# A change to a kernel

A Trainium2 kernel in raw Bass for eight cores. Each change is traced through the code before it is run; then its result is given, and at the end why.

## The inputs

From the reference program:

~~~python
kernel_name = 'mk_decoder_postln_d2_seqx_r8_44b737'
~~~

The reference program's inputs, by name, type and shape, before any split over the cores:

~~~text
x: float32 [32, 64, 256]
ctx_1024: float32 [32, 64, 128]
mask_BxS2_bf1: bool [32, 64]
L0_attn_Wq: float32 [256, 256]
L0_attn_Wk: float32 [16, 256]
L0_attn_Wv: float32 [16, 256]
L0_attn_Wo: float32 [256, 256]
L0_xattn_Wq: float32 [256, 2048]
L0_xattn_Wk: float32 [128, 2048]
L0_xattn_Wv: float32 [128, 2048]
L0_xattn_Wo: float32 [2048, 256]
L0_xattn_gq: float32 [128]
L0_xattn_gk: float32 [128]
L0_ffn_w_gate: int8 [256, 1024]
L0_ffn_w_up: int8 [256, 1024]
L0_ffn_w_down: int8 [1024, 256]
L0_ffn_s_gate: float32 [1024]
L0_ffn_s_up: float32 [1024]
L0_ffn_s_down: float32 [256]
L1_attn_Wq_c: float32 [256, 64]
L1_attn_Wq_up: float32 [64, 2048]
L1_attn_Wk: float32 [256, 128]
L1_attn_Wv: float32 [256, 128]
L1_attn_W_comp: float32 [4096, 128]
L1_attn_q_norm_w: float32 [128]
L1_attn_k_norm_w: float32 [128]
L1_attn_sink: float32 [16]
L1_attn_Wg: float32 [4, 512, 256]
L1_attn_Wo: float32 [1024, 256]
L1_xattn_Wq: float32 [256, 2048]
L1_xattn_Wk: float32 [128, 1024]
L1_xattn_Wv: float32 [128, 1024]
L1_xattn_Wo: float32 [2048, 256]
L1_ffn_wq_gate: int32 [704, 256]
L1_ffn_s_gate: float32 [704]
L1_ffn_wq_up: int32 [704, 256]
L1_ffn_s_up: float32 [704]
L1_ffn_wq_down: int32 [256, 704]
L1_ffn_s_down: float32 [256]
~~~

## The kernel

This version passes the check below. Parts that the changes do not touch are left out, as marked.

~~~python
from contextlib import ExitStack
import concourse.bass as bass
from concourse import mybir
F32 = mybir.dt.float32
BF16 = mybir.dt.bfloat16
F32R = mybir.dt.float32r
I32 = mybir.dt.int32
I8 = mybir.dt.int8
U8 = mybir.dt.uint8
ALU = mybir.AluOpType
ACT = mybir.ActivationFunctionType
AX = mybir.AxisListType
NCORES = 8
P = 128
B, T, D = 32, 64, 256
CB = B // NCORES
CN = CB * T
NT = CN // P
KD = D // P
H, HD = 16, 128
NP = H // 2
NU = H // 4
# ... lines 23 to 29 left out
FF1N = 704
FF1P = 6 * P
KEY_BANK = {("kt0", 2): 4, ("kt0", 3): 5, ("kt0", 6): 4, ("kt0", 7): 5}
def step_order():
# ... lines 34 to 40 stand in the diff
    behind = [("v1", 4, 0), ("va", 0), ("v1", 4, 1), ("v1", 5, 0), ("vt1", 3), ("v1", 5, 1)] + valued1(3)
    rest = [("k1", i) for i in range(4)] + [("q1", i) for i in range(NP)]
    steps, uses, at = early + late + rope + behind + rest, {}, {}
    fixed = dict(KEY_BANK)
    fixed.update((("w0", u, l), l) for u in range(NU) for l in both)
    fixed.update((("q0", i), i % 2) for i in range(NP))
# ... lines 47 to 49 left out
    fixed.update(zip(behind, (1, 0, 7, 1, 0, 7, 1, 0, 1, 7)))
    for n, name in enumerate(steps):
        b = fixed[name] if name in fixed else (0, 1, 7)[n % 3] if n < len(early) else n % 2
        uses[b] = uses.get(b, 0) + 1
# ... lines 54 to 59 stand in the diff
        self.eng, self.sem, self.n = eng, sem, 0
    def count(self, ins):
        ins.then_inc(self.sem, 1)
        self.n += 1
        return self.n
    def then(self, ins):
        self.eng.wait_ge(self.sem, self.count(ins))
def build(nc, a, out):
    ctx = ExitStack()
    step_no = {name: n for name, (n, _, _) in STEP_AT.items()}
    with ctx:
        def sb(name, shape, dt=F32):
            return ctx.enter_context(nc.sbuf_tensor(name, shape, dt))
        def sem(name):
            return ctx.enter_context(nc.semaphore(name))
# ... lines 75 to 95 left out
        X = sb("X", [P, NT, D])
        first = sb("first", [P, 800])
        early = sb("early", [P, 456])
        late = sb("late", [P, 828])
        Y = sb("Y", [P, NT, D])
        VT = sb("VT", [P, 2, 2 * CN])
        Eflat = sb("E", [P, 2 * 8 * W1])
        PT = sb("PT", [P, 1024])
# ... lines 104 to 123 left out
        bst = sb("bst", [P, NT, 6])
        mv = sb("mv", [P, NT, 2])
        std, rstd = sb("std", [P, NT]), sb("rstd", [P, NT])
        cks = sb("cks", [16, 4])
        eps = sb("eps", [P, 4])
        eps5, eps6, eps6b, minus128 = (eps[:, i:i + 1] for i in range(4))
        ps = ctx.enter_context(nc.psum_tensor("ps", [P, 8, 512], F32))
        XT, a0k_w, a0v_w = view(first, 0, KD, CN), view(first, 512, KD, P), view(first, 768, KD, 16)
        ident, causal, headmask, ctxT = view(early, 0, P), view(early, P, T), view(early, 192, 8), view(early, 200, CN)
# ... lines 133 to 146 left out
        VO = S3[:].rearrange("p (q b n) -> p q b n", b=CB, n=D)
# ... lines 148 to 152 left out
        wg_w, wo_w = view(S6, 0, H, D), view(S6, 4096, 8, D)
# ... lines 154 to 173 left out
        PTx = PT[:].rearrange("p (s q t m) -> p s q t m", s=2, q=2, t=NT)
# ... lines 175 to 178 left out
        x_hi, x_lo = (r[:, 0:KD * CN].rearrange("p (k n) -> p k n", k=KD) for r in (HI, LO))
        f1_raw = [f1_f32[:, 1408 * j:1408 * (j + 1)].rearrange("p (k n) -> p k n", n=FF1N) for j in range(2)]
        f1_parts = ((f1d, f1_f32[:, 2816:4096].rearrange("p (j n) -> p j n", n=D), slice(0, P), (slice(0, 5), slice(None))),
                    (f1d, f1_tail[0:64], slice(0, 64), (5, slice(None))),
                    (f1g, f1_raw[0], slice(0, P), (slice(None), slice(0, FF1N))),
                    (f1u, f1_raw[1], slice(0, P), (slice(None), slice(0, FF1N))))
        h_hi, h_lo = (r[:, KD * CN:2 * KD * CN].rearrange("p (k n) -> p k n", k=2) for r in (HI, LO))
        (d_x, d_first, d_early, d_a0, d_a0o, d_xv, d_xq, d_const, d_f0, d_l1, d_l1o, d_up, d_comp, d_x1, d_kw, d_x1q, d_f1, d_ck, d_out) = (
            sem("d_" + n) for n in ("x", "first", "early", "a0", "a0o", "xv", "xq", "const", "f0", "l1", "l1o", "up", "comp", "x1", "kw",
                                    "x1q", "f1", "ck", "out"))
        d_xk, d_xo = [sem(f"d_xk{i}") for i in range(2)], [sem(f"d_xo{i}") for i in range(2)]
        v_own, a_own, g_own = sem("v_own"), sem("a_own"), sem("g_own")
# ... lines 191 to 197 stand in the diff
            sem("a0_" + n) for n in ("w", "qmm", "kmm", "vmm", "q", "k", "vbd", "kbd"))
        k_sq, k_red, k_ln, k_rs, k_norm = (sem("k_" + n) for n in ("sq", "red", "ln", "rs", "norm"))
        q_sq, q_sum, r_ln, r_row, r_T, r_rq, r_scale = (sem(n) for n in ("q_sq", "q_sum", "r_ln", "r_row", "r_T", "r_rq", "r_scale"))
        rope_done, plain_done, rot_read = sem("rope_done"), sem("plain_done"), sem("rot_read")
        f0_cvt, f1_cvt, f1_hi, f1_int = (sem(n) for n in ("f0_cvt", "f1_cvt", "f1_hi", "f1_int"))
        q1_whi, q1_wlo, q1_xhi, q1_xlo = (sem("q1_" + n) for n in ("whi", "wlo", "xhi", "xlo"))
        g_mm, g_cp = sem("g_mm"), sem("g_cp")
        f_xhi, f_xlo, f_mm, f_silu, f_hid, f_hhi, f_hlo, f_down = (
            [sem(f"f{i}_{n}") for i in range(2)] for n in ("xhi", "xlo", "mm", "silu", "hid", "hhi", "hlo", "down"))
        (l_qcmm, l_qc, l_kmm, l_kcp, l_ckmm, l_cksum, l_ksq, l_ksum, l_kln, l_krs, l_keys, l_ckss, l_ckln, l_ckrs, l_ckv, l_ckT) = (
            sem("l_" + n) for n in ("qcmm", "qc", "kmm", "kcp", "ckmm", "cksum", "ksq", "ksum", "kln", "krs", "keys", "ckss", "ckln",
# ... lines 209 to 211 left out
        def unit(n, *more):
            U = Unit()
            U.s_done, U.s_free, U.exp, U.p_ready, U.t_done, U.pt_ready, U.o_done = (
                sem(f"{n}_{w}") for w in ("s_done", "s_free", "exp", "p_ready", "t_done", "pt_ready", "o_done"))
            return U, [sem(f"{n}_{w}") for w in more]
        U0, (U0.v_done, U0.ot_v) = unit("sa0", "v_done", "ot_v")
        U1, (U1.z_ready,) = unit("xa0", "z_ready")
        U3, (U3.tanh, U3.cz, U3.cexp, U3.v_done, U3.ot_a, U3.ot_v) = unit("sa1", "tanh", "cz", "cexp", "v_done", "ot_a", "ot_v")
        U4, _ = unit("xa1")
# ... lines 221 to 224 left out
        def bank(i, n=512):
            return ps[:, i, 0:n]
        def step_bank(*step):
            return STEP_AT[step][1]
        def wait_copied(eng, *step):
# ... lines 230 to 235 stand in the diff
        def _(sp):
            def load(dst, src, s):
                sp.dma_start(dst, src).then_inc(s, 16)
            load(first[:], a["first"], d_first)
# ... lines 240 to 245 left out
            for half in range(2):
                load(view(S1, 4096 + 2048 * half, 2048), a["x0_o"][:, 2048 * half:2048 * half + 2048], d_xo[half])
# ... lines 248 to 257 left out
            sp.wait_ge(y_done, 1)
            load(view(S6, 0, 6144), a["l1_o"], d_l1o)
            sp.wait_ge(step_mm, step_no["q0", NP - 1] + 1)
# ... lines 261 to 263 left out
            sp.wait_ge(y_done, 3)
# ... lines 265 to 268 left out
            sp.wait_ge(step_mm, step_no["v1", NP - 1, 1] + 1)
# ... lines 270 to 272 left out
            for n, t in enumerate((1, 0)):
                sp.wait_ge(ln_done, NT * 5 + n + 1)
                sp.dma_start(out[t], X[:, t, :]).then_inc(d_out, 16)
# ... lines 276 to 279 left out
        def _(g):
# ... lines 281 to 297 left out
            for i in range(8):
# ... lines 299 to 301 left out
                g.tensor_tensor(ksq[:, i, :], raw, raw, ALU.mult).then_inc(k_sq, 1)
# ... lines 303 to 307 left out
            for i in range(8):
                t, q = i % 2, i // 2
                raw = kraw[:, t, 4 * q:4 * q + 4, :]
                g.tensor_tensor(raw, raw, krs0[:, t, 4 * q:4 * q + 4].unsqueeze(2).broadcast_to([P, 4, HD]),
                                ALU.mult).then_inc(k_norm, 1)
            for c in range(NU):
                cut = slice(512 * c, 512 * c + 512)
                g.wait_ge(q1_whi, c + 1)
                g.tensor_tensor(x1q_lo[:, :, cut], x1q_w[:, :, cut], x1q_hi[:, :, cut].bitcast(F32), ALU.subtract).then_inc(q1_wlo, 1)
            for n, (w, src, p, at) in enumerate(f1_parts):
                g.wait_ge(f1_hi, n + 1)
                lo, hi = w[1][(p,) + at], w[0][(p,) + at].bitcast(F32)
                if n >= 2:
                    for k in range(KD):
                        g.tensor_tensor(lo[:, k], src[:, k], hi[:, k], ALU.subtract).then_inc(f1_cvt, 1)
                elif n == 0:
                    for k in range(0, 5, 2):
                        g.tensor_tensor(lo[:, k:min(k + 2, 5)], src[:, k:min(k + 2, 5)], hi[:, k:min(k + 2, 5)], ALU.subtract).then_inc(f1_cvt, 1)
                else:
                    g.tensor_tensor(lo, src, hi, ALU.subtract).then_inc(f1_cvt, 1)
            for w in f1g + f1u:
                g.tensor_scalar(w[:, :, FF1N:FF1P], ones[:].rearrange("p (k n) -> p k n", k=KD), 0.0, None, ALU.mult).then_inc(f1_cvt, 1)
            g.wait_ge(y_read, 7)
            g.tensor_tensor(Y[:, 0, :], Y[:, 0, :], X[:, 0, :], ALU.add).then_inc(y_sum, 1)
        @block.tensor
        def _(pe):
            mm = pe.matmul
            issued = []
            def step(*name):
                n = len(issued)
                assert STEPS[n] == name, (STEPS[n], name)
                issued.append(name)
                _, b, use = STEP_AT[name]
# ... lines 341 to 348 stand in the diff
                last.then_inc(xt_psum, 1)
            def cross_keys0(i):
                t, q = i % 2, i // 2
# ... lines 352 to 356 left out
                mm(bank(b), ctxT[:, t * P:(t + 1) * P], xk_w[:, q * 512:(q + 1) * 512], start=True, stop=True).then_inc(step_mm, 1)
            def cross_keysT0(i):
                b = step("kt0", i)
                pe.wait_ge(k_norm, 2 * (i // 2) + 2)
                for l in range(2):
                    for t in range(NT):
                        last = pe.transpose(ps[:, b, l * CN + t * P:l * CN + (t + 1) * P], kraw[:, t, 2 * i + l, :], ident)
                last.then_inc(step_mm, 1)
# ... lines 365 to 369 left out
            def values_out(vo, p, half, o_w, slot, shared):
                b = step(vo, p, half)
                wait_copied(pe, "vt" + vo[1], slot)
                for j in range(2):
                    for l in range(2):
                        s = 2 * half + j
                        x = VT[:, slot % 2, (p % 2 if shared else l) * CN + s * T:(p % 2 if shared else l) * CN + (s + 1) * T]
                        last = mm(ps[64 * l:64 * l + 64, b, j * D:(j + 1) * D], x, o_w[:, 2 * p + l, :], start=True, stop=True,
                                  skip_group_check=True)
                last.then_inc(step_mm, 1)
            def values0(i):
# ... lines 381 to 385 left out
                for l in range(2):
                    last = mm(ps[:, at, l * D:(l + 1) * D], xv_w[:, 2 * i + l, :], xo_w[:, 2 * i + l, :], start=True, stop=True,
                              skip_group_check=True)
# ... lines 389 to 396 left out
            def keys1(i):
                b = step("k1", i)
                for l in range(2):
                    last = mm(ps[:, b, l * CN:(l + 1) * CN], x1k_w[:, 2 * i + l, :], ctxT, start=True, stop=True, skip_group_check=True)
                last.then_inc(step_mm, 1)
            def queries(name, i, w, between=None):
                b = step(name, i)
                for l in range(2):
# ... lines 405 to 407 left out
                    for k in range(KD):
                        last = mm(ps[:, b, l * CN:(l + 1) * CN], w[:, k, h * HD:(h + 1) * HD], XT[:, k, :], start=k == 0, stop=k == 1,
                                  skip_group_check=True)
                last.then_inc(step_mm, 1)
            def square_sums(u):
                first, last_, b = ((0, 1, scale_bank(0)), (2, 3, scale_bank(1)))[u // 2]
                pe.wait_ge(q_sq, 2 * u + 2)
                for g in range(4):
                    last = mm(ps[32 * g:32 * g + 32, b, 0:CN], pick[:, 32 - u:64 - u], SQ[:, u % 2, g, :], start=u == first, stop=u == last_,
                              skip_group_check=True)
# ... lines 418 to 435 left out
            def score(U, u, b, w, keys, masked=False):
# ... lines 437 to 449 left out
                last.then_inc(U.s_done, 1)
            def turn_pairs(U, u):
                pe.wait_ge(U.p_ready, u + 1)
# ... lines 453 to 457 left out
                last.then_inc(U.t_done, 1)
            def weigh0(u):
                pe.wait_ge(U1.pt_ready, u + 1)
# ... lines 461 to 463 left out
                for t in range(NT):
                    for j in range(2):
                        for l in range(2):
                            rows = slice(64 * l, 64 * l + 64)
                            o = ps[:, at[l], :].rearrange("p (q t j m) -> p q t j m", q=2, t=NT, j=2)[:, :, t, j, :]
                            last = mm(o, ctxk[rows, 2 * t + j, :], PTx[rows, u % 2, :, t, j * T:(j + 1) * T], start=True, stop=True,
                                      skip_group_check=True)
                            if (t, j) == (1, 1):
                                last.then_inc(step_mm, 1)
            def project0(u):
                for l in range(2):
                    wait_copied(pe, "w0", u, l)
                if u == 0:
                    pe.wait_ge(y_read, 2)
                for l in range(2):
                    for q in range(2):
                        for t in range(NT):
                            last = mm(Yp[:, t, :], OTx[:, u % 2, l, q, t * P:(t + 1) * P], vo_w[:, 4 * u + 2 * q + l, :],
# ... lines 482 to 498 stand in the diff
            last.then_inc(a0_kmm, 1)
            for b in range(CB):
                for j in range(2):
                    for k in range(KD):
                        last = mm(ps[64 * j:64 * j + 64, 3, b * 32 + 16 * j:b * 32 + 16 * j + 16], XT[:, k, b * T:(b + 1) * T],
                                  a0v_w[:, k, :], start=k == 0, stop=k == 1, skip_group_check=True)
            last.then_inc(a0_vmm, 1)
            def score0(u):
# ... lines 507 to 512 left out
                if u >= 2:
                    pe.wait_ge(U0.s_free, u - 1)
# ... lines 515 to 518 left out
                last.then_inc(U0.s_done, 1)
# ... lines 520 to 522 left out
            for i in range(2):
                for k in range(KD):
                    last = mm(ps[:, 5, i * CN:(i + 1) * CN], a0q_w[:, k, i * P:(i + 1) * P], XT[:, k, :], start=k == 0, stop=k == 1,
                              skip_group_check=True)
# ... lines 527 to 535 left out
            def turn0(u):
                pe.wait_ge(U0.p_ready, u + 1)
                for m in range(4):
                    last = pe.transpose(ps[:, 3, m * P:(m + 1) * P], e0[:, u % 2, m * P:(m + 1) * P], ident)
                last.then_inc(U0.t_done, 1)
# ... lines 541 to 546 stand in the diff
                                  start=True, stop=True, skip_group_check=True)
                last.then_inc(U0.v_done, 1)
            def project0_self(u):
                t, hf = divmod(u, 2)
# ... lines 551 to 556 stand in the diff
            turn0(0)
            values0(2)
            weigh0_self(0)
            score0(2)
# ... lines 561 to 563 left out
            weigh0_self(1)
            score0(3)
            values0(4)
            turn0(2)
            project0_self(1)
            values0(5)
            weigh0_self(2)
# ... lines 571 to 586 stand in the diff
                for i in (2 * u, 2 * u + 1):
                    wait_copied(pe, "kt0", i)
                    wait_copied(pe, "q0", i)
                if u >= 2:
                    pe.wait_ge(U1.s_free, u - 1)
# ... lines 592 to 599 stand in the diff
                    square_sums(i // 2 - 1)
                if i == 3:
                    score1(0)
                if i == 4:
# ... lines 604 to 629 left out
            def ffn(i, weights):
                L = (2, 5)[i]
# ... lines 632 to 636 left out
                for j in range(nj + 2):
# ... lines 638 to 648 left out
                    if j >= 2:
# ... lines 650 to 655 left out
                        for t, n in by_tile if i == 1 and q == nj - 1 else by_part:
# ... lines 657 to 659 left out
                            last = mm(Yp5[t] if i == 1 else Yp[:, t, :], h[0:m, q % 2, t * P:(t + 1) * P], w[2][0:m, q, :],
                                      start=n == 0 and q == 0 and (t == 0 or i == 1), stop=n == len(downs) - 1 and q == nj - 1,
                                      skip_group_check=True)
# ... lines 663 to 730 left out
            mm(ps[:, 2, 0:CN], ones[:], l1k, start=True, stop=True).then_inc(l_ksum, 1)
# ... lines 732 to 738 left out
            pe.transpose(ps[:, 2, CN:CN + 16], ckv, ident[0:16, 0:16]).then_inc(l_ckT, 1)
# ... lines 740 to 749 left out
            def group_product(u):
                pe.wait_ge(U3.ot_v, u + 1)
                pe.wait_ge(U3.ot_a, u + 1)
# ... lines 753 to 758 left out
                for half in range(KD):
                    for h in range(4):
                        last = mm(ps[:, 7, half * CN:(half + 1) * CN], wg_w[:, 4 * u + h, half * P:(half + 1) * P], OTu[:, u % 2, :, h, :],
                                  start=h == 0, stop=h == 3, skip_group_check=True)
                last.then_inc(g_mm, 1)
            def project(u):
# ... lines 765 to 775 stand in the diff
            values_out("v1", 5, 1, x1o_w, 2, True)
            for u in range(NU):
                pe.wait_ge(U3.p_ready, u + 1)
                for q in range(2):
                    for t in range(NT):
                        for l in range(2):
                            last = pe.transpose(ps[0:W1, 4 + q, (t * 2 + l) * P:(t * 2 + l + 1) * P], E[:, u % 2, (q * NT + t) * 2 + l, :], ident)
                last.then_inc(U3.t_done, 1)
# ... lines 784 to 788 left out
                pe.wait_ge(U3.pt_ready, u + 1)
# ... lines 790 to 794 left out
                for t in range(NT):
                    for j in range(2):
                        o = bank(t).rearrange("p (q l m) -> p q l m", q=2, l=2)[:, :, :, j * T:(j + 1) * T]
                        last = mm(o, vals[0:W1, 2 * t + j, :], PTl[0:W1, :, t, :, j * T:(j + 1) * T], start=True, stop=True,
                                  skip_group_check=True)
                last.then_inc(U3.v_done, 1)
                if u + 2 < NU:
                    score3(u + 2)
                if u >= 1:
                    project(u - 1)
# ... lines 805 to 813 stand in the diff
                for i in (2 * u, 2 * u + 1):
                    wait_copied(pe, "q1", i)
                if u >= 2:
                    pe.wait_ge(U4.s_free, u - 1)
                score(U4, u, 4 + u % 2, T, lambda h, s: kT1[:, h // 2, s * T:(s + 1) * T], masked=True)
            for i in range(NP):
# ... lines 820 to 824 left out
                for l in range(2):
                    h = 2 * i + l
                    for n, (w, x) in enumerate(((x1q_hi, x_hi), (x1q_lo, x_hi), (x1q_hi, x_lo))):
                        if x is x_lo and h == 0:
                            pe.wait_ge(q1_xlo, 1)
                        for k in range(KD):
                            last = mm(ps[:, b, l * CN:(l + 1) * CN], w[:, k, h * HD:(h + 1) * HD], x[:, k, :], start=n == 0 and k == 0,
                                      stop=n == 2 and k == 1, skip_group_check=True)
# ... lines 833 to 837 left out
                if i == 6:
                    turn_pairs(U4, 0)
                    score4(2)
            for u in range(1, NU):
# ... lines 842 to 852 stand in the diff
            assert len(issued) == len(STEPS)
        @block.scalar
        def _(act):
            act_ = act.activation
            def step_copy(dst, step):
                n, b, _ = STEP_AT[step]
                act.wait_ge(step_mm, n + 1)
                act_(dst, bank(b), ACT.Copy).then_inc(step_free[b], 1)
            def xt_copy(n):
# ... lines 862 to 871 stand in the diff
                act.wait_ge(q_sum, (NU // 2, NU)[n])
                act_(rrows[n], ps[:, scale_bank(n), 0:CN], ACT.Ln, scale=scale, bias=bias).then_inc(r_ln, 1)
                act.wait_ge(r_ln, n + 1)
                act_(rrows[n], rrows[n], ACT.Exp, scale=-0.5).then_inc(r_row, 1)
            def turned_scales():
# ... lines 877 to 879 left out
                act_(rq[:], rq[:], ACT.Ln, bias=eps6b).then_inc(r_ln, 1)
                act.wait_ge(r_ln, 3)
                act_(rq[:], rq[:], ACT.Exp, scale=-0.5).then_inc(r_scale, 1)
            act.preload_act_table_set("natural_log_exp_and_others")
            def exp0(u):
                act.wait_ge(U0.s_free, u + 1)
                act_(e0[:, u % 2, :], e0[:, u % 2, :], ACT.Exp, scale=0.25).then_inc(U0.exp, 1)
# ... lines 887 to 892 left out
            act_(q0T.rearrange("p a n -> p (a n)"), bank(5), ACT.Copy).then_inc(a0_q, 1)
# ... lines 894 to 899 left out
            def turned0(u):
                act.wait_ge(U0.t_done, u + 1)
                if u >= 1:
                    act.wait_ge(U0.v_done, u)
                act_(PT0, bank(3), ACT.Copy).then_inc(U0.pt_ready, 1)
# ... lines 905 to 915 left out
            act_(kss[:], kss[:], ACT.Ln, scale=1.0 / HD, bias=eps5).then_inc(k_ln, 1)
            act.wait_ge(k_ln, 1)
            act_(krs0[:], kss[:], ACT.Exp, scale=-0.5).then_inc(k_rs, 1)
            act.wait_ge(d_const, N_CONST)
            act_(gqk_c, gq_c, ACT.Copy, scale=gk_c).then_inc(gains, 1)
            act_(qkw_c, qw_c, ACT.Copy, scale=kw_c).then_inc(gains, 1)
# ... lines 922 to 924 left out
            turned0(3)
            def turned_keys(i):
                n, b, _ = STEP_AT["kt0", i]
# ... lines 928 to 936 stand in the diff
                wait_copied(act, "q0", i)
                if u >= 2:
                    act.wait_ge(q_sum, u - 1)
                act_(SQ[:, u % 2, 2 * half:2 * half + 2, :], qT[:, 2 * i:2 * i + 2, :], ACT.Square).then_inc(q_sq, 1)
            def exp_pairs(U, u):
                act.wait_ge(U.z_ready if U is U1 else U.s_free, u + 1)
                act_(E64[:, u % 2], E64[:, u % 2], ACT.Exp, scale=HD ** -0.5).then_inc(U.exp, 1)
            def turned_pairs(U, u):
                act.wait_ge(U.t_done, u + 1)
                if u >= 2 and U is U1:
                    act.wait_ge(step_mm, step_no["w0", u - 2, 1] + 1)
                elif u >= 2:
                    act.wait_ge(U.o_done, u - 1)
                act_(PTx[:, u % 2].rearrange("p q t m -> p (q t m)"), bank(2 + u % 2), ACT.Copy).then_inc(U.pt_ready, 1)
# ... lines 951 to 958 left out
            last_n, last_b, _ = STEP_AT["q0", NP - 1]
            act.wait_ge(step_mm, last_n + 1)
            act.wait_ge(q_sum, NU - 2)
            act_(SQ[:, 1, 2:4, :].rearrange("p h n -> p (h n)"), bank(last_b), ACT.Square).then_inc(q_sq, 1)
# ... lines 963 to 966 left out
            def weighed(u):
                if u >= 2:
                    act.wait_ge(U1.o_done, u - 1)
# ... lines 970 to 1019 left out
            def plain_copy(u):
                n, b, _ = STEP_AT["qn", u]
# ... lines 1022 to 1028 left out
            def turned_squares(u):
                _, b, _ = STEP_AT["qr", u]
# ... lines 1031 to 1054 left out
            def exp3(u, beside=None):
# ... lines 1056 to 1059 left out
                for q in range(2):
                    for l in range(2):
                        h = 4 * u + 2 * q + l
                        x = E[:, u % 2, 4 * q:4 * q + 4, 0:T].rearrange("p (t l) k -> p l t k", l=2)[:, l]
                        act_(x, x, ACT.Exp, scale=50.0, bias=sinkneg[:, h:h + 1]).then_inc(U3.exp, 1)
                if beside:
                    beside()
                act.wait_ge(U3.cz, u + 1)
                act_(cb[:, u % 2], cb[:, u % 2], ACT.Exp).then_inc(U3.cexp, 1)
# ... lines 1069 to 1074 left out
            for u in range(NU):
                act.wait_ge(U3.t_done, u + 1)
                if u >= 1:
                    act.wait_ge(U3.v_done, u)
                act_(PT[0:W1, :].rearrange("p (q m) -> p q m", q=2), ps[0:W1, 4:6, :], ACT.Copy).then_inc(U3.pt_ready, 1)
# ... lines 1080 to 1083 left out
                act.wait_ge(U3.v_done, u + 1)
                if u >= 2:
                    act.wait_ge(U3.o_done, u - 1)
                act_(OTu[:, u % 2, 1].rearrange("p h m -> p (h m)"), bank(1), ACT.Copy).then_inc(U3.ot_a, 1)
                if u + 2 < NU:
                    exp3(u + 2)
                if u == 0:
                    act.wait_ge(d_x1q, 16)
                    act.wait_ge(rope_done, NP)
                    act.wait_ge(d_ck, 16 * CB)
                cut = slice(512 * u, 512 * u + 512)
                act_(x1q_hi[:, :, cut], x1q_w[:, :, cut], ACT.Copy).then_inc(q1_whi, 1)
                if u == 2:
                    act.wait_ge(d_f1, 32)
                for c in ((), (), (0, 1), (2, 3))[u]:
                    part = f1_f32[:, 1024 * c:1024 * c + 1024]
# ... lines 1100 to 1111 stand in the diff
                w, src, p, at = f1_parts[n]
                act_(w[0][(p,) + at], src, ACT.Copy).then_inc(f1_hi, 1)
            for i in range(NP):
                step_copy(qT[:, 2 * i:2 * i + 2, :].rearrange("p h n -> p (h n)"), ("q1", i))
                if i in (1, 2):
                    ffn1_high(i - 1)
                if i in (3, 5):
                    exp_pairs(U4, i // 2 - 1)
                if i == 6:
                    turned_pairs(U4, 0)
            for u in range(NU):
                if u >= 1:
                    turned_pairs(U4, u)
# ... lines 1125 to 1142 stand in the diff
                else:
                    tt(Y[:], Yp, scale_row.unsqueeze(1).broadcast_to([P, NT, D]), ALU.mult).then_inc(y_read, 1)
                v.wait_ge(y_read, L + 2)
                if scale_row is not None:
                    order.then(tt(Y[:], Y[:], X[:], ALU.add))
                for t in range(NT):
                    stats = v.bn_stats(bst[:, t, :], Y[:, t, :])
                order.then(stats)
# ... lines 1151 to 1162 stand in the diff
                v.wait_ge(step_mm, step_no[step] + 1)
                return step_bank(*step)
            def values_copy(vo, p, half):
                b = step_wait((vo, p, half))
                v.tensor_copy(VO[:, p, 2 * half:2 * half + 2, :].rearrange("p b n -> p (b n)"), bank(b)).then_inc(step_free[b], 1)
            v.memset(minus128, -128.0)
            v.memset(eps5, 1e-5).then_inc(y_read, 1)
# ... lines 1170 to 1172 left out
            order.then(v.tensor_copy(identb[:], ident))
            v.tensor_copy(causalb[:], causal.unsqueeze(1).broadcast_to([P, 8, T])).then_inc(const_v, 1)
            v.wait_ge(a0_kmm, 1)
            v.tensor_copy(k0T, bank(2, CN)).then_inc(a0_k, 1)
# ... lines 1177 to 1184 left out
            def raw_keys(i):
                t, q = i % 2, i // 2
                b = step_wait(("k0", i))
                v.tensor_copy(kraw[:, t, 4 * q:4 * q + 4, :].rearrange("p h n -> p (h n)"), bank(b)).then_inc(step_free[b], 1)
            def key_sums(i):
                t, q = i % 2, i // 2
                v.wait_ge(k_sq, i + 1)
                red(kss[:, t, 4 * q:4 * q + 4], ksq[:, i, :].rearrange("p (h n) -> p h n", n=HD), AX.X, ALU.add).then_inc(k_red, 1)
            def front0(u):
                e = e0[:, u % 2, :].rearrange("p (h k) -> p h k", k=T)
                s = bank(4 + u % 2).rearrange("p (h k) -> p h k", k=T)
                v.wait_ge(U0.s_done, u + 1)
                if u >= 1:
                    v.wait_ge(U0.s_free, u)
                order.then(red(mx[:], s, AX.X, ALU.max))
                if u >= 2:
                    v.wait_ge(U0.t_done, u - 1)
                tt(e, s, over(mx[:], T), ALU.subtract).then_inc(U0.s_free, 1)
# ... lines 1203 to 1217 left out
            def divide0(u):
                e = e0[:, u % 2, :].rearrange("p (h k) -> p h k", k=T)
                v.wait_ge(U0.exp, u + 1)
                order.then(red(sm[:], e, AX.X, ALU.add))
                order.then(v.reciprocal(rs[:], sm[:]))
                tt(e, e, over(rs[:], T), ALU.mult).then_inc(U0.p_ready, 1)
# ... lines 1224 to 1228 left out
            tt(a0q_w[:, 0:KD, :], a0q_w[:, 0:KD, :], a0q_w[:, KD:2 * KD, :], ALU.add).then_inc(a0_w, 1)
# ... lines 1230 to 1238 left out
            def weighed0(u):
                v.wait_ge(U0.v_done, u + 1)
                if u >= 2:
                    v.wait_ge(U0.o_done, u - 1)
                v.tensor_copy(OT0[:, u % 2, :], bank(2, P)).then_inc(U0.ot_v, 1)
# ... lines 1244 to 1248 left out
            key_sums(6)
            divide0(2)
            weighed0(1)
            front0(3)
# ... lines 1253 to 1268 stand in the diff
                if u >= 1:
                    v.wait_ge(U.s_free, u)
                order.then(red(mx[:], s, AX.X, ALU.max))
                if beside:
                    beside()
                if u >= 2:
                    v.wait_ge(U.t_done, u - 1)
                return tt(e, s, over(mx[:], T), ALU.subtract)
            def softmax_scale(U, u):
                v.wait_ge(U.s_free, u + 1)
                tt(E64[:, u % 2], E64[:, u % 2], over(rq[:, u, :], T), ALU.mult).then_inc(U.z_ready, 1)
            def softmax_divide(U, u, masked=False):
                e = E64[:, u % 2]
                v.wait_ge(U.exp, u + 1)
# ... lines 1283 to 1287 left out
                tt(e, e, over(rs[:], T), ALU.mult).then_inc(U.p_ready, 1)
# ... lines 1289 to 1298 left out
            def turned_sums():
                v.wait_ge(r_T, 3)
                for t in range(NT):
                    parts = ps[:, scale_bank(2), t * P:(t + 1) * P].rearrange("p (i l q r) -> p r q l i", i=2, l=2, q=2)[:, 0:NU]
                    added = red(rq[:].rearrange("p u (q t l) -> p u q t l", q=2, t=NT)[:, :, :, t, :], parts, AX.X, ALU.add)
                    if t == 0:
                        order.then(added)
                added.then_inc(r_rq, 1)
                v.wait_ge(r_scale, 1)
# ... lines 1308 to 1315 stand in the diff
                    sinks()
                if i in (3, 4):
                    softmax_max(U1, i - 3).then_inc(U1.s_free, 1)
# ... lines 1319 to 1326 left out
            softmax_max(U1, 3, beside=lambda: query_scales(1)).then_inc(U1.s_free, 1)
# ... lines 1328 to 1333 left out
            def ffn(i, su, xt_no):
# ... lines 1335 to 1337 left out
                tt(x_lo.rearrange("p k n -> p (k n)"), bank(7), x_hi.rearrange("p k n -> p (k n)").bitcast(F32),
                   ALU.subtract).then_inc(f_xlo[i], 1)
                for j in range(nj + 1):
                    if j < nj:
                        m = sizes[j]
                        v.wait_ge(f_silu[i], j + 1)
                        v.scalar_tensor_tensor(out=silu_b[0:m, j % 2, :], in0=ps[0:m, 4 + j % 2, 0:CN], scalar=su[0:m, j:j + 1],
                                               in1=silu_b[0:m, j % 2, :], op0=ALU.mult, op1=ALU.mult).then_inc(f_hid[i], 1)
                    if j >= 1:
                        m = sizes[j - 1]
                        v.wait_ge(f_hhi[i], j)
                        tt(h_lo[0:m, (j - 1) % 2, :], silu_b[0:m, (j - 1) % 2, :], h_hi[0:m, (j - 1) % 2, :].bitcast(F32),
                           ALU.subtract).then_inc(f_hlo[i], 1)
# ... lines 1351 to 1379 left out
            for g in range(1, 4):
                add = tt(ckt, ckt, ps[32 * g:32 * g + 16, 5, 0:HD], ALU.add)
# ... lines 1382 to 1422 left out
            def back3(u):
# ... lines 1424 to 1427 left out
                v.wait_ge(U3.cexp, u + 1)
                csummed = order.count(red(csum[:], c, AX.X, ALU.add))
                v.wait_ge(v_own, summed)
                added = order.count(tt(sm[:], sm[:], sinkexp8[:, u, :], ALU.add))
                v.wait_ge(v_own, csummed)
                cinverse = order.count(v.reciprocal(cinv[:], csum[:]))
                v.wait_ge(v_own, added)
                inverse = order.count(v.reciprocal(rs[:], sm[:]))
                v.wait_ge(v_own, cinverse)
                tt(e[:, :, T:W1], c[:, :, 0:NB], over(cinv[:], NB), ALU.mult)
                v.wait_ge(v_own, inverse)
                tt(sw, sw, over(rs[:], T), ALU.mult).then_inc(U3.p_ready, 1)
            def group_copy(u):
                v.wait_ge(g_mm, u + 1)
                if u >= 2:
                    v.wait_ge(U3.o_done, u - 1)
                v.tensor_copy(VT[:, u % 2, :], bank(7)).then_inc(g_cp, 1)
# ... lines 1445 to 1463 left out
                    front3(u + 2)
                    compressed3(u + 2)
            group_copy(NU - 1)
# ... lines 1467 to 1473 stand in the diff
                softmax_max(U4, u).then_inc(U4.s_free, 1)
            for u in range(2):
                softmax_divide(U4, u, masked=True)
# ... lines 1477 to 1498 stand in the diff
    pos = np.arange(T, dtype=f)
    tok = np.arange(P) % T
    key = np.arange(T)
# ... lines 1502 to 1504 left out
    part = np.arange(D) % 16
# ... lines 1506 to 1590 left out
~~~

## The check

Each version is built for the chip and then run in the instruction-level simulator with its race detector on. The run must end, and the outputs must be finite and agree with the reference within bounds. A version can fail by a data race, a semaphore race, a deadlock, NaN or inf, wrong values, a read of memory that it has not written, or a refusal by the build. The simulator fills memory that was never written with NaN and refuses most reads of bytes that still belong to an earlier tile.

## Change 1, to the kernel above

~~~diff
--- before.py
+++ after.py
@@ -34,7 +34,7 @@
     both = (0, 1)
     early = [("k0", i) for i in range(8)] + [("va0", i) for i in range(8)] + [("kt0", 0), ("kt0", 1)]
     turned1, valued1 = (lambda g: [("vt1", g)]), (lambda g: [("v1", p, j) for p in (2 * g, 2 * g + 1) for j in both])
-    late = [("kt0", i) for i in range(2, 7)] + [("q0", 0), ("kt0", 7)] + [("q0", i) for i in range(1, NP)]
+    late = [("kt0", i) for i in range(2, 6)] + [("q0", 0), ("kt0", 6), ("q0", 1), ("kt0", 7)] + [("q0", i) for i in range(2, NP)]
     weighed = lambda u: [("w0", u, l) for l in both]
     late += weighed(0) + turned1(0) + weighed(1) + turned1(1) + weighed(2) + weighed(3) + valued1(0) + turned1(2) + valued1(1)
     rope = [(name, u) for u in range(NU) for name in ("qr", "qp", "qn")]
@@ -54,6 +54,8 @@
         at[name] = (n, b, uses[b])
     return steps, at
 STEPS, STEP_AT = step_order()
+BY_TILE = (0, 3, 4, 5)
+NORMS = [sum(NT if n in BY_TILE else 1 for n in range(L)) for L in range(6)]
 LAST_V1 = {b: max((n for n in STEPS if n[0] == "v1" and STEP_AT[n][1] == b), key=STEPS.index) for b in (0, 1, 7)}
 class Order:
     def __init__(self, eng, sem):
@@ -191,7 +193,8 @@
         d_ctxk, gains = sem("d_ctxk"), sem("gains")
         const_v, const_g, const_a = sem("const_v"), sem("const_g"), sem("const_a")
         step_mm, step_free = sem("step_mm"), {b: sem(f"step_free{b}") for b in (0, 1, 3, 4, 5, 7)}
-        y_sum = sem("y_sum")
+        y_sum, y0_read = sem("y_sum"), sem("y0_read")
+        y3_done, y4_done = sem("y3_done"), sem("y4_done")
         xt_psum, xt_ready = sem("xt_psum"), sem("xt_ready")
         y_done, y_read, ln_var, ln_log, ln_std, ln_done = (sem(n) for n in ("y_done", "y_read", "ln_var", "ln_log", "ln_std", "ln_done"))
         a0_w, a0_qmm, a0_kmm, a0_vmm, a0_q, a0_k, a0_vbd, a0_kbd = (
@@ -230,6 +233,7 @@
             _, b, use = STEP_AT[step]
             eng.wait_ge(step_free[b], use)
         Yp = ps[:, 6, :].rearrange("p (t n) -> p t n", n=D)
+        Y3p, Y4p = ps[:, 2, 0:D], ps[:, 0, 0:D]
         Yp5 = [ps[:, 6, 0:D], ps[:, 1, 0:D]]
         block = ctx.enter_context(nc.Block())
         @block.sync
@@ -341,8 +345,10 @@
                 if use >= 2:
                     pe.wait_ge(step_free[b], use - 1)
                 return b
-            def transposes(L):
+            def transposes(L, between=None):
                 for t in range(NT):
+                    if t == 1 and between:
+                        between()
                     pe.wait_ge(ln_done, NT * (L - 1) + t + 1)
                     for k in range(KD):
                         last = pe.transpose(ps[:, 7, k * CN + t * P:k * CN + (t + 1) * P], X[:, t, k * P:(k + 1) * P], ident)
@@ -482,17 +488,27 @@
                                       start=u == 0 and l == 0 and q == 0 and t == 0, stop=u == NU - 1 and l == 1 and q == 1,
                                       skip_group_check=True)
                 last.then_inc(y_done if u == NU - 1 else U1.o_done, 1)
-            def weigh_pairs(U, L, u):
-                pe.wait_ge(U.pt_ready, u + 1)
+            def weigh4(u):
+                pe.wait_ge(U4.pt_ready, u + 1)
                 if u == 0:
-                    pe.wait_ge(y_read, L + 1)
+                    pe.wait_ge(y_read, 5)
                 for q in range(2):
                     for t in range(NT):
                         for j in range(2):
                             last = mm(ps[64 * j:64 * j + 64, 6, t * D:(t + 1) * D], PTx[:, u % 2, q, t, j * T:(j + 1) * T],
-                                      VO[:, 2 * u + q, 2 * t + j, :], start=u == 0 and q == 0 and t == 0, stop=u == NU - 1 and q == 1,
+                                      VO[:, 2 * u + q, 2 * t + j, :], start=u == 0 and q == 0 and t == 0, stop=u == 1 and q == 1 and t == 1,
                                       skip_group_check=True)
-                last.then_inc(y_done if u == NU - 1 else U.o_done, 1)
+                last.then_inc(U4.o_done, 1)
+            def weigh4_last():
+                for t in range(NT):
+                    for u in (2, 3):
+                        pe.wait_ge(U4.pt_ready, u + 1)
+                        for q in range(2):
+                            for j in range(2):
+                                rows = slice(64 * j, 64 * j + 64)
+                                last = mm((Yp[rows, 0, :], Y4p[rows])[t], PTx[:, u % 2, q, t, j * T:(j + 1) * T], VO[:, 2 * u + q, 2 * t + j, :],
+                                          start=t == 1 and u == 2 and q == 0, stop=u == 3 and q == 1, skip_group_check=True)
+                    last.then_inc((y4_done, y_done)[t], 1)
             pe.wait_ge(d_first, 16)
             for k in range(KD):
                 last = mm(ps[:, 2, 0:CN], a0k_w[:, k, :], XT[:, k, :], start=k == 0, stop=k == 1)
@@ -541,6 +557,8 @@
             def weigh0_self(u):
                 t = u // 2
                 pe.wait_ge(U0.pt_ready, u + 1)
+                if u == 3:
+                    pe.wait_ge(U0.ot_v, 3)
                 for m in range(4):
                     for j in range(2):
                         last = mm(ps[32 * m:32 * m + 32, 2, j * T:(j + 1) * T], v0bd[:, 2 * t + j, :], PT0[:, m * P + j * T:m * P + (j + 1) * T],
@@ -551,6 +569,8 @@
                 pe.wait_ge(U0.ot_v, u + 1)
                 if u == 0:
                     pe.wait_ge(d_a0o, 16)
+                if u == 2:
+                    pe.wait_ge(y0_read, 1)
                 last = mm(Yp[:, t, :], OT0[:, u % 2, :], a0o_w[:, hf, :], start=u == 0, stop=hf == 1, skip_group_check=True)
                 last.then_inc(y_done if u == 3 else U0.o_done, 1)
             pe.wait_ge(a0_vbd, 1)
@@ -571,16 +591,16 @@
             values0(6)
             values0(7)
             turn0(3)
+            cross_keysT0(0)
+            weigh0_self(3)
             project0_self(2)
-            weigh0_self(3)
-            for i in range(2):
-                cross_keysT0(i)
+            cross_keysT0(1)
             project0_self(3)
-            for i in range(2, 6):
+            for i in range(2, 4):
                 cross_keysT0(i)
             wait_copied(pe, *max((n for n in STEPS[:STEPS.index(("q0", 0))] if step_bank(*n) == 7), key=STEPS.index))
-            transposes(1)
-            cross_keysT0(6)
+            transposes(1, lambda: cross_keysT0(4))
+            cross_keysT0(5)
             pe.wait_ge(xt_ready, 1)
             pe.wait_ge(d_xq, 16)
             def score1(u):
@@ -592,8 +612,8 @@
                 score(U1, u, 4 + u % 2, T, lambda h, s: kT0[:, h, s * T:(s + 1) * T])
             for i in range(NP):
                 queries("q0", i, xq_w, (lambda: query_scales(0)) if i == 5 else None)
-                if i == 0:
-                    cross_keysT0(7)
+                if i < 2:
+                    cross_keysT0(6 + i)
                 if i == 1:
                     pe.wait_ge(const_g, 3)
                 if i >= 2 and i % 2 == 0:
@@ -765,11 +785,18 @@
                 pe.wait_ge(g_cp, u + 1)
                 if u == 0:
                     pe.wait_ge(y_read, 4)
+                if u == NU - 1:
+                    for t in range(NT):
+                        for half in range(KD):
+                            last = mm((Yp[:, 0, :], Y3p)[t], VT[:, u % 2, half * CN + t * P:half * CN + (t + 1) * P],
+                                      wo_w[:, KD * u + half, :], start=t == 1 and half == 0, stop=half == KD - 1, skip_group_check=True)
+                        last.then_inc((y3_done, y_done)[t], 1)
+                    return
                 for half in range(KD):
                     for t in range(NT):
                         last = mm(Yp[:, t, :], VT[:, u % 2, half * CN + t * P:half * CN + (t + 1) * P], wo_w[:, KD * u + half, :],
-                                  start=u == 0 and half == 0 and t == 0, stop=u == NU - 1 and half == KD - 1, skip_group_check=True)
-                last.then_inc(y_done if u == NU - 1 else U3.o_done, 1)
+                                  start=u == 0 and half == 0 and t == 0, stop=u == NU - 2 and half == KD - 1 and t == 1, skip_group_check=True)
+                last.then_inc(U3.o_done, 1)
             values_out("v1", 4, 1, x1o_w, 2, True)
             values_out("v1", 5, 0, x1o_w, 2, True)
             turned1(3)
@@ -805,9 +832,10 @@
             group_product(NU - 1)
             keys1(0)
             project(NU - 1)
-            for i in range(1, 4):
+            for i in range(1, 3):
                 keys1(i)
             transposes(4)
+            keys1(3)
             def score4(u):
                 if u == 0:
                     wait_copied(pe, "k1", 3)
@@ -842,11 +870,13 @@
                 turn_pairs(U4, u)
                 if u == 1:
                     score4(3)
-                weigh_pairs(U4, 4, u - 1)
-            weigh_pairs(U4, 4, NU - 1)
-            for _ in range(3):
-                mm(bank(0), ident, VO[:, 0, 0:2, :].rearrange("p b n -> p (b n)"), start=True, stop=True)
-            transposes(5)
+                if u < 3:
+                    weigh4(u - 1)
+            weigh4_last()
+            def unread(n):
+                for _ in range(n):
+                    mm(bank(1), ident, VO[:, 0, 0:2, :].rearrange("p b n -> p (b n)"), start=True, stop=True)
+            transposes(5, lambda: unread(1))
             pe.wait_ge(f1_hi, 4)
             pe.wait_ge(f1_cvt, 12)
             ffn(1, [(f1g[s], f1u[s], f1d[s]) for s in range(2)])
@@ -862,10 +892,15 @@
                 act.wait_ge(xt_psum, n)
                 act_(XT.rearrange("p k n -> p (k n)"), bank(7), ACT.Copy).then_inc(xt_ready, 1)
             def ln_rstd(L):
-                act.wait_ge(ln_var, L + 1)
+                act.wait_ge(ln_var, NORMS[L] + 1)
                 act_(std[:], mv[:, :, 1], ACT.Ln, bias=eps5).then_inc(ln_log, 1)
-                act.wait_ge(ln_log, L + 1)
+                act.wait_ge(ln_log, NORMS[L] + 1)
                 act_(rstd[:], std[:], ACT.Exp, scale=-0.5).then_inc(ln_std, 1)
+            def ln_tile(L, n, t):
+                act.wait_ge(ln_var, NORMS[L] + n + 1)
+                act_(std[:, t:t + 1], mv[:, t, 1:2], ACT.Ln, bias=eps5).then_inc(ln_log, 1)
+                act.wait_ge(ln_log, NORMS[L] + n + 1)
+                act_(rstd[:, t:t + 1], std[:, t:t + 1], ACT.Exp, scale=-0.5).then_inc(ln_std, 1)
             def values_copy(vo, p, half):
                 step_copy(VO[:, p, 2 * half:2 * half + 2, :].rearrange("p b n -> p (b n)"), (vo, p, half))
             def q_scales(n, scale, bias):
@@ -928,9 +963,11 @@
                 act.wait_ge(step_mm, n + 1)
                 act_(kT0[:, 2 * i:2 * i + 2, :].rearrange("p h n -> p (h n)"), bank(b), ACT.Copy, scale=gqk_c).then_inc(step_free[b], 1)
             act.wait_ge(gains, 2)
-            for i in (0, 1, 2, 4):
+            ln_tile(0, 0, 0)
+            for i in (0, 1, 2):
                 turned_keys(i)
-            ln_rstd(0)
+            ln_tile(0, 1, 1)
+            turned_keys(4)
             xt_copy(1)
             def squares(i):
                 u, half = divmod(i, 2)
@@ -1100,12 +1137,15 @@
                     act_(part, part.bitcast(I32), ACT.Identity, bias=minus128).then_inc(f1_int, 1)
             act_(f1_tail[0:64], f1_tail[0:64].bitcast(I32), ACT.Identity, bias=minus128[0:64]).then_inc(f1_int, 1)
             act.preload_act_table_set("natural_log_exp_and_others")
-            for k in (0, 2, 3):
+            def turned_keys1(k):
                 step_copy(kT1[:, 2 * k:2 * k + 2, :].rearrange("p h n -> p (h n)"), ("k1", k))
-                if k == 0:
-                    ln_rstd(3)
+            turned_keys1(0)
+            for t in range(NT):
+                ln_tile(3, t, t)
+            turned_keys1(2)
             act.wait_ge(xt_psum, 4)
             act_(x_hi.rearrange("p k n -> p (k n)"), bank(7), ACT.Copy).then_inc(q1_xhi, 1)
+            turned_keys1(3)
             def ffn1_high(n):
                 if n == 0:
                     act.wait_ge(f1_int, 5)
@@ -1125,18 +1165,16 @@
                 if u + 2 < NU:
                     exp_pairs(U4, u + 2)
                     ffn1_high(u + 2)
-            ln_rstd(4)
+            for t in range(NT):
+                ln_tile(4, t, t)
             ffn(1, sg1, 5, 5)
             for n, t in enumerate((1, 0)):
-                act.wait_ge(ln_var, 6 + n)
-                act_(std[:, t:t + 1], mv[:, t, 1:2], ACT.Ln, bias=eps5).then_inc(ln_log, 1)
-                act.wait_ge(ln_log, 6 + n)
-                act_(rstd[:, t:t + 1], std[:, t:t + 1], ACT.Exp, scale=-0.5).then_inc(ln_std, 1)
+                ln_tile(5, n, t)
         @block.vector
         def _(v):
             order = Order(v, v_own)
             tt, ts_, red = v.tensor_tensor, v.tensor_scalar, v.tensor_reduce
-            def layer_norm(L, scale_row=None, beside=None):
+            def layer_norm(L, scale_row=None):
                 v.wait_ge(y_done, L + 1)
                 if scale_row is None:
                     tt(Y[:], Yp, X[:], ALU.add).then_inc(y_read, 1)
@@ -1151,12 +1189,32 @@
                 for t in range(NT):
                     aggregate = v.bn_aggr(mv[:, t, :], bst[:, t, :])
                 aggregate.then_inc(ln_var, 1)
-                if beside:
-                    beside()
-                v.wait_ge(ln_std, L + 1)
+                v.wait_ge(ln_std, NORMS[L] + 1)
                 for t in range(NT):
                     ts_(X[:, t, :], Y[:, t, :], mv[:, t, 0:1], rstd[:, t:t + 1], ALU.subtract, ALU.mult).then_inc(ln_done, 1)
                 v.wait_ge(ln_done, NT * (L + 1))
+            def tile_stats(t):
+                order.then(v.bn_stats(bst[:, t, :], Y[:, t, :]))
+                v.bn_aggr(mv[:, t, :], bst[:, t, :]).then_inc(ln_var, 1)
+            def tile_norm(L, n, t):
+                v.wait_ge(ln_std, NORMS[L] + n + 1)
+                ts_(X[:, t, :], Y[:, t, :], mv[:, t, 0:1], rstd[:, t:t + 1], ALU.subtract, ALU.mult).then_inc(ln_done, 1)
+                v.wait_ge(ln_done, NT * L + n + 1)
+            def last_tile_apart(L, done, apart):
+                v.wait_ge(done, 1)
+                order.then(tt(Y[:, 0, :], Yp[:, 0, :], X[:, 0, :], ALU.add))
+                partly = order.count(tt(Y[:, 1, :], Yp[:, 1, :], X[:, 1, :], ALU.add))
+                tile_stats(0)
+                if L == 4:
+                    tile_norm(L, 0, 0)
+                v.wait_ge(y_done, L + 1)
+                v.wait_ge(v_own, partly)
+                tt(Y[:, 1, :], apart, Y[:, 1, :], ALU.add).then_inc(y_read, 1)
+                v.wait_ge(y_read, L + 2)
+                tile_stats(1)
+                if L == 3:
+                    tile_norm(L, 0, 0)
+                tile_norm(L, 1, 1)
             def over(x, n):
                 return x.unsqueeze(2).broadcast_to([P, 8, n])
             def step_wait(step):
@@ -1253,16 +1311,24 @@
             key_sums(7)
             divide0(3)
             weighed0(2)
+            v.wait_ge(d_x, 16)
+            tt(Y[:, 0, :], Yp[:, 0, :], X[:, 0, :], ALU.add).then_inc(y0_read, 1)
+            v.wait_ge(y0_read, 1)
+            tile_stats(0)
             weighed0(3)
+            tile_norm(0, 0, 0)
             v.wait_ge(gains, 2)
             def turned_keys(i):
                 b = step_wait(("kt0", i))
                 v.tensor_scalar(kT0[:, 2 * i:2 * i + 2, :].rearrange("p h n -> p (h n)"), bank(b), gqk_c, None,
                                 ALU.mult).then_inc(step_free[b], 1)
-            v.wait_ge(d_x, 16)
-            layer_norm(0, beside=lambda: turned_keys(3))
+            v.wait_ge(y_done, 1)
+            tt(Y[:, 1, :], Yp[:, 1, :], X[:, 1, :], ALU.add).then_inc(y_read, 1)
+            v.wait_ge(y_read, 2)
+            tile_stats(1)
+            tile_norm(0, 1, 1)
+            turned_keys(3)
             turned_keys(5)
-            turned_keys(6)
             def softmax_max(U, u, beside=None):
                 e, s = E64[:, u % 2], bank(4 + u % 2).rearrange("p (g k) -> p g k", k=T)
                 v.wait_ge(U.s_done, u + 1)
@@ -1308,8 +1374,8 @@
             for i in range(NP - 1):
                 b = step_wait(("q0", i))
                 v.tensor_copy(qT[:, 2 * i:2 * i + 2, :].rearrange("p h n -> p (h n)"), bank(b)).then_inc(step_free[b], 1)
-                if i == 0:
-                    turned_keys(7)
+                if i < 2:
+                    turned_keys(6 + i)
                 if i == 0:
                     masks()
                 if i == 1:
@@ -1467,7 +1533,8 @@
             def second_keys():
                 b = step_wait(("k1", 1))
                 v.tensor_copy(kT1[:, 2:4, :].rearrange("p h n -> p (h n)"), bank(b)).then_inc(step_free[b], 1)
-            layer_norm(3, beside=second_keys)
+            last_tile_apart(3, y3_done, Y3p)
+            second_keys()
             v.wait_ge(q1_xhi, 1)
             tt(x_lo.rearrange("p k n -> p (k n)"), bank(7), x_hi.rearrange("p k n -> p (k n)").bitcast(F32), ALU.subtract).then_inc(q1_xlo, 1)
             for u in range(2):
@@ -1477,22 +1544,18 @@
             for u in range(2, NU):
                 softmax_max(U4, u).then_inc(U4.s_free, 1)
                 softmax_divide(U4, u, masked=True)
-            layer_norm(4)
+            last_tile_apart(4, y4_done, Y4p)
             ffn(1, su1, 5)
-            def statistics5(t):
-                order.then(v.bn_stats(bst[:, t, :], Y[:, t, :]))
-                v.bn_aggr(mv[:, t, :], bst[:, t, :]).then_inc(ln_var, 1)
             v.wait_ge(y_done, 6)
             tt(Y[:, 0, :], Yp5[0], sd1, ALU.mult).then_inc(y_read, 1)
             v.wait_ge(y_done, 7)
             order.then(tt(Y[:, 1, :], Yp5[1], sd1, ALU.mult))
             order.then(tt(Y[:, 1, :], Y[:, 1, :], X[:, 1, :], ALU.add))
-            statistics5(1)
+            tile_stats(1)
             v.wait_ge(y_sum, 1)
-            statistics5(0)
+            tile_stats(0)
             for n, t in enumerate((1, 0)):
-                v.wait_ge(ln_std, 6 + n)
-                ts_(X[:, t, :], Y[:, t, :], mv[:, t, 0:1], rstd[:, t:t + 1], ALU.subtract, ALU.mult).then_inc(ln_done, 1)
+                tile_norm(5, n, t)
 def tables():
     import numpy as np
     f = np.float32
~~~

### Trace

1. Hunks in order.
- `late`: `kt0 6` and `kt0 7` follow `q0 0` and `q0 1`.
- `BY_TILE`, `NORMS`: offsets for `ln_var`, `ln_log`, `ln_std`.
- New semaphores `y0_read`, `y3_done`, `y4_done`.
- `Y3p` in bank 2, `Y4p` in bank 0.
- `transposes` takes a callback between tiles.
- `weigh4` and `weigh4_last` replace `weigh_pairs`.
- `weigh0_self(3)` waits on `ot_v`; `project0_self(2)` waits on `y0_read`; PE order around `cross_keysT0` changes.
- `project(3)` is split by tile; `keys1(3)` follows `transposes(4)`.
- The three dummy matmuls on bank 0 become one on bank 1.
- ACT: `ln_tile`, reordered `turned_keys` and `turned_keys1`.
- Vector: `tile_stats`, `tile_norm`, `last_tile_apart`, layer 0 by tile, later `turned_keys(6)` and `(7)`, moved `second_keys`.

2. Step table. New late steps: kt0 2..5 at n=18..21, q0 0 at 22, kt0 6 at 23, q0 1 at 24, kt0 7 at 25, q0 2 at 26. Later numbers do not move. kt0 4 takes bank 0 (20%2), kt0 5 bank 1, kt0 2/6 bank 4, kt0 3/7 bank 5. PE issues 0, 1, 2, 3, then 4 inside `transposes(1)`, 5, q0 0, 6, q0 1, 7. The assert `STEPS[n] == name` holds.

3. Do the norm counts agree? `NORMS` = 0, 2, 3, 4, 6, 8. `ln_var` rises by 2, 1, 1, 2, 2, 2 across layers. `ln_tile(3,0,0)` waits for 5, `ln_tile(4,0,0)` for 7, and layer 5 for 9 and 10. `ln_done` keeps two per layer, so `transposes(4)` waiting for 7 and 8 and `transposes(5)` waiting for 9 and 10 match `tile_norm`. `y_read` starts at 1 from the eps5 memset and reaches 2, 3, 4, 5, 6, 7 over the layers; `weigh4` waits for 5, `project` for 4, and GpSimd for 7. Counts agree.

4. Layer 0, early read. Vector runs `tt(Y[:, 0, :], Yp[:, 0, :], ...)` after `weighed0(2)`, which waits on `U0.o_done` only for 1. Is `project0_self(1)` complete? `weighed0(2)` also waits for `v_done` 3, raised by `weigh0_self(2)`, which PE issues after `project0_self(1)`. The Trainium skill (TensorE) states that matmuls complete in program order, so tile 0 is final. PE's next write to bank 6 is `project0_self(2)`, held by `pe.wait_ge(y0_read, 1)`. No overlap in bank 6. Tile 1 needs no new start: u=0's start cleared the whole bank's bits and tile 1 has not been written.

5. Bank 2 in layer 0: `weigh0_self(3)` now precedes `project0_self(2)`, losing that function's `ot_v` 3 wait. The new `if u == 3: pe.wait_ge(U0.ot_v, 3)` restores it.

6. Does layer 0 lock up? PE after `turn0(3)`: `cross_keysT0(0)` needs `k_norm` 2, which depends on `key_sums`, all before `weighed0(2)` on Vector. `weigh0_self(3)` needs `turned0(3)` on ACT, before any `ln_tile`. Vector's `tile_norm(0,0,0)` follows `weighed0(3)` and needs ACT's `ln_tile(0,0,0)`, whose `ln_var` 1 came earlier. ACT then takes kt0 0, 1, 2, all issued before `transposes(1)`, and `ln_tile(0,1,1)`, which needs `y_done` 1 from `project0_self(3)`, not gated by `transposes(1)`. kt0 4 needs only `ln_done` 1. Vector's `turned_keys(3)`, then `(5)`, run after both norms. No cycle.

7. Banks 4 and 5 in layer 1. kt0 6 reuses bank 4 after kt0 2 is freed by ACT; kt0 7 reuses bank 5 after `turned_keys(3)`. Can `score1(0)` overwrite bank 4 before `turned_keys(6)` reads it? It waits for the copy of q0 1, and Vector copies q0 1 after `turned_keys(6)` in its FIFO. `score1(1)` waits for q0 2, copied after `turned_keys(7)`. `square_sums(0)` at i==2 requires only q0 0 and 1 squared, which now does not imply `turned_keys(7)`; it matters only if `scale_bank(0)` is bank 5, and that definition is left out. `scale_bank(0)` stays open over u=0 and u=1 while scores use 4 and 5, which speaks against it.

8. `project(3)`. u=0..2 accumulate both tiles in bank 6; u=3 adds to tile 0 without start, then raises `y3_done`, then writes tile 1 into `Y3p` with start at half 0. Vector reads bank 6 while PE writes bank 2, so no collision. The sum is Yp1 + X1 + Y3p, which is complete. Bank 2's earlier contents were score and sum scratch; the exact score3 lines are left out, but `p_ready` 4 and the `ot` waits precede this point. The next printed bank 2 writer, `turn_pairs(U4, 0)`, waits for `p_ready` from Vector after the norm. `U3.o_done` still reaches 3, and the largest printed wait is 2.

9. Keys of layer 4. PE: keys1(1), keys1(2) after ACT frees k1 0, then `transposes(4)`, then keys1(3). Vector reaches `second_keys` after the norms, with no need of keys1(3). ACT does k1 0, `ln_tile(3)`, k1 2, `x_hi` (needs `transposes(4)`), k1 3. No cycle. keys1(3) now reads `x1k_w` after `x_hi` may have been written; `x_hi` lies in `HI` and `ctxT` in `early`. The definition of `x1k_w` is left out, so its overlap with `HI` cannot be checked.

10. `weigh4_last`. Loop u=1 issues `weigh4(0)`, u=2 `weigh4(1)`, u=3 none. `turned_pairs` for u=2 and 3 wait for `o_done` 1 and 2, which those give. Tile 0 accumulates u=2, 3 in bank 6; tile 1 goes to bank 0 with start at u=2, q=0 for each j, in separate quadrants, so neither start clears the other. PTx slots 0 and 1 are reread for t=1 and no u=4 rewrites them. Bank 0's last q1 result was copied: `score4(3)` waited for q1 6 and 7.

11. Layer 4 reads. Vector reads bank 6 after `y4_done` while PE writes bank 0; later it reads `Y4p` after `y_done` 5 while PE writes bank 7 and the dummy matmul writes bank 1. Bank 1's last copy was also waited for. `tt(Y[:, 1, :], apart, Y[:, 1, :])` has one PSUM input, legal on VectorE, and `v_own` orders its SBUF input. `tile_norm(4,0,0)` before the `y_done` wait needs only ACT, while PE needs nothing from it for tile 1.

12. `std` and `rstd` columns: ACT's Exp waits on `ln_log`, Vector on `ln_std`, and the next layer's `ln_var` follows `ln_done`. `tile_stats` waits between `bn_stats` and `bn_aggr` through `order.then`. Closed.

13. No fault follows from the printed lines. The riskiest access is the early read of `Yp[:, 0]`, closed by `v_done` 3 behind `project0_self(1)` and by `pe.wait_ge(y0_read, 1)`. What remains is the unseen `scale_bank` and `x1k_w`. Forecast: a pass.

Verdict before the run: it passes the check (chance of passing: 87 in 100).

### Result

The version passed the check. It also gave the right result on a Trainium2 chip.

## Why change 1 passed

A near version failed with a data race:

~~~text
PsumBankConflict: PSUM bank conflict (core 0): PE WRITE(ps) and the earlier DVE READ(ps) both use PSUM bank 2, partitions 0-31, and nothing orders them: the earlier instruction is DVE instruction #47 and engine PE is only synchronized with DVE instructions through #46.
Prior Instruction I-2194 : DVE TensorCopy wait:S[sa0_o_done]>=1 out=[dt.float32@PT_set+512:[[1024, 128], [1, 128]]] in=[dt.float32@ps_set+1024:[[4096, 128], [1, 128]]]  update:S[sa0_ot_v]++1
[cut]
~~~

From that version to this one:

~~~diff
--- before.py
+++ after.py
@@ -558,4 +558,6 @@
                 t = u // 2
                 pe.wait_ge(U0.pt_ready, u + 1)
+                if u == 3:
+                    pe.wait_ge(U0.ot_v, 3)
                 for m in range(4):
                     for j in range(2):
~~~

The change issues `weigh0_self(3)` before `project0_self(2)`. Both `weigh0_self` and the Vector copy `v.tensor_copy(OT0[:, u % 2, :], bank(2, P))` use PSUM bank 2. In the old order `project0_self(2)` ran first, and its `pe.wait_ge(U0.ot_v, u + 1)` held PE until the third copy had read bank 2. With the order swapped, that wait comes after the matmuls that overwrite the bank.

The line that keeps this right is the pair `if u == 3:` / `pe.wait_ge(U0.ot_v, 3)` inside `weigh0_self`. The near version lacks exactly these two lines. Its message names a PE write and an earlier Vector read of bank 2, partitions 0-31. The read is a TensorCopy that waits `sa0_o_done` >= 1, starts at `ps_set+1024` and updates `sa0_ot_v`. The wait value 1 is `U0.o_done` at u=2, so it is `weighed0(2)`; the write is not printed by name, but the only PE writes to bank 2 between `weigh0_self(2)` and the `ot_v` 3 wait in `project0_self(2)` are those of `weigh0_self(3)`, and its `m` = 0 matmuls write partitions 0-31. `pt_ready` 4 comes from ACT and depends on `v_done` 3, which shows that PE wrote the bank, not that Vector has read it.

The deciding rule is on the Trainium skill's PSUM page: two engines on one bank and quadrant must be ordered. The message applies it.

The trace in hindsight. The forecast was right, and step 5 decided it: it saw that the swap "losing that function's `ot_v` 3 wait" is made good by the new wait in `weigh0_self`. Step 13 ranked the early read of `Yp[:, 0]` as riskiest, though the near version broke at bank 2.

Step 7 rested on the left-out `scale_bank`, step 8 on the left-out score lines, and step 9 on the left-out `x1k_w`. The simulator pass settles all three doubts as far as its race detector and value check reach; the version also gave the right result on the chip. The recounted step numbers (18 to 26), `NORMS` and `y_read` counts hold. One phrase in step 6 is too strong: kt0 4 does not need "only `ln_done` 1", since `cross_keysT0(4)` also waits for `k_norm` 6; that count comes from GpSimd and does not depend on the norms, so the conclusion stands.

To carry over. When PE work is reordered, list the waits inside each moved function that also protected the one now issued earlier, and check that a PSUM bank's last reader is still waited for before its next matmul.
